# A change to a kernel

A Trainium2 kernel in raw Bass. Each change is traced through the code before it is run; then its result is given, and at the end why.

## The inputs

The reference program's inputs, by name, type and shape:

~~~text
x: float32 [8, 64, 128]
ctx_768: float32 [8, 1601, 96]
mask_BxS2_bk0: bool [8, 1601]
mask_BxS_bf1: bool [8, 64]
mask_BxS2_bf1: bool [8, 1601]
L0_xattn_ln_x_g: float32 [96]
L0_xattn_ln_x_b: float32 [96]
L0_xattn_ln_l_g: float32 [128]
L0_xattn_ln_l_b: float32 [128]
L0_xattn_qn_g: float32 [64]
L0_xattn_kn_g: float32 [64]
L0_xattn_Wq: float32 [128, 128]
L0_xattn_Wkv: float32 [256, 96]
L0_xattn_Wlkv: float32 [256, 128]
L0_xattn_Wo: float32 [128, 128]
L0_xattn_bo: float32 [128]
L0_attn_ln_weight: float32 [128]
L0_attn_ln_bias: float32 [128]
L0_attn_k_weight: float32 [512, 128]
L0_attn_q_weight: float32 [512, 128]
L0_attn_bias: float32 [128]
L0_ffn_clip_x: float32 [1]
L0_ffn_clip_down: float32 [1]
L0_ffn_w_gate: float32 [352, 128]
L0_ffn_w_up: float32 [352, 128]
L0_ffn_w_down: float32 [128, 352]
L1_xattn_Wq: float32 [128, 1024]
L1_xattn_Wk: float32 [96, 1024]
L1_xattn_Wv: float32 [96, 1024]
L1_xattn_Wo: float32 [1024, 128]
L1_xattn_bo: float32 [128]
L1_attn_w_q: float32 [16, 64, 128]
L1_attn_w_k: float32 [16, 64, 128]
L1_attn_w_v: float32 [16, 64, 128]
L1_attn_w_o: float32 [128, 1024]
L1_ffn_Wg: float32 [8, 128, 512]
L1_ffn_Wu: float32 [8, 128, 512]
L1_ffn_Wd: float32 [8, 512, 128]
L2_xattn_w_q: float32 [128, 1024]
L2_xattn_w_k: float32 [96, 1024]
L2_xattn_w_v: float32 [96, 1024]
L2_xattn_w_out: float32 [1024, 128]
L2_xattn_b_out: float32 [128]
L2_attn_qkv_w: float32 [384, 128]
L2_attn_qkv_b: float32 [384]
L2_attn_proj_w: float32 [128, 128]
L2_attn_proj_b: float32 [128]
L2_ffn_weight: float32 [128, 128]
L3_xattn_Wq: float32 [128, 128]
L3_xattn_Wk: float32 [96, 128]
L3_xattn_Wv: float32 [96, 128]
L3_xattn_W_film_in: float32 [128, 256]
L3_xattn_b_film_in: float32 [256]
L3_xattn_W_film_out: float32 [128, 256]
L3_xattn_b_film_out: float32 [256]
L3_xattn_g_norm_in: float32 [128]
L3_xattn_b_norm_in: float32 [128]
L3_xattn_g_norm_out: float32 [128]
L3_xattn_b_norm_out: float32 [128]
L3_xattn_g_ffn: float32 [128]
L3_xattn_b_ffn: float32 [128]
L3_xattn_W1: float32 [128, 512]
L3_xattn_b1: float32 [512]
L3_xattn_W2: float32 [512, 128]
L3_xattn_b2: float32 [128]
L3_xattn_log_dt: float32 [128]
L3_xattn_A_re: float32 [128, 64]
L3_xattn_A_im: float32 [128, 64]
L3_xattn_C_re: float32 [128, 64]
L3_xattn_C_im: float32 [128, 64]
L3_xattn_D_skip: float32 [128]
L3_xattn_mod_gate: float32 []
L3_attn_Wq: float32 [128, 128]
L3_attn_Wk: float32 [128, 128]
L3_attn_Wv: float32 [128, 128]
L3_attn_Wo: float32 [128, 128]
L3_attn_compressibility: float32 [16, 1, 1]
L3_attn_phase_threshold: float32 [16, 1, 1]
L3_ffn_W_router: float32 [128, 8]
L3_ffn_b_router: float32 [8]
L3_ffn_W1: float32 [8, 128, 512]
L3_ffn_b1: float32 [8, 512]
L3_ffn_W2: float32 [8, 512, 128]
L3_ffn_b2: float32 [8, 128]
~~~

## The kernel

This version passes the check below. Parts that the changes do not touch are left out, as marked.

~~~python
from contextlib import ExitStack
import concourse.bass as bass
import concourse.mybir as mybir
F32 = mybir.dt.float32
BF16 = mybir.dt.bfloat16
U8 = mybir.dt.uint8
ALU = mybir.AluOpType
ACT = mybir.ActivationFunctionType
AX = mybir.AxisListType
P = 128
B, S, D = 8, 64, 128
NK, DC = 1601, 96
TOK = B * S
NT = TOK // P
NCH = (NK + P - 1) // P
FULL = NK // P
LASTK = NK - FULL * P
BANK = 512
NEG = -1.0e30
# ... lines 20 to 25 left out
        self.sem, self.base = sem, 0
    def __call__(self, n):
        return self.base + n
class View(Flag):
    def __init__(self, flag, total):
        self.sem, self.base = flag.sem, flag.base
# ... lines 32 to 34 left out
        self.eng, self.sem, self.n = eng, sem, 0
# ... lines 36 to 39 left out
class Arena:
    def __init__(self, tile, cols):
        self.tile, self.cols, self.at = tile, cols, 0
    def take(self, cols, dt=F32):
        n = cols if dt == F32 else (cols + 1) // 2
        a = self.tile[:, self.at:self.at + n]
        self.at += n
        assert self.at <= self.cols, (self.at, self.cols)
        if dt != F32:
            a = a.bitcast(dt)
        return a
class G:
    pass
def flags(g, **totals):
    made = {}
    for name, total in totals.items():
        if name not in g.flag:
            g.flag[name] = Flag(g.new_sem(name))
        made[name] = View(g.flag[name], total)
    return made
def steps(g, f, **order):
    made = dict(f)
    for name, events in order.items():
        if name not in g.flag:
            g.flag[name] = Flag(g.new_sem(name))
# ... lines 65 to 67 left out
VEC_ROWS = [
# ... lines 69 to 77 left out
    ("l3x_skip", "L3_xattn_D_skip", 1, D), ("l3x_dt", "L3_xattn_log_dt", 1, D),
]
# ... lines 80 to 86 stand in the diff
        names[name] = n
        n += rows
    b1row = n
    n += 32
    nvec = n + 4
    g.col = lambda name, i=0, width=P: g.vcols[0:width, names[name] + i:names[name] + i + 1]
    g.moe_b1 = lambda e, c: g.vcols[:, b1row + 4 * e + c:b1row + 4 * e + c + 1]
# ... lines 94 to 101 stand in the diff
            e.dma_start(g.vrows[r:r + rows, 0:width], g.a[arg].rearrange("(r w) -> r w", w=width)).then_inc(f["vec_in"].sem, 16)
        e.dma_start(g.vrows[b1row:b1row + 32, :], g.a["L3_ffn_b1"].rearrange("e (c w) -> (e c) w", w=P)).then_inc(f["vec_in"].sem, 16)
        for i, arg in enumerate(("L0_xattn_qn_g", "L0_xattn_kn_g")):
# ... lines 105 to 110 stand in the diff
            e.dma_start(g.scal[:, 8 * i:8 * i + w], g.a[arg].partition_broadcast(P)).then_inc(f["bc_in"].sem, 16)
        e.dma_start(g.scal[:, 24:25], g.a["L3_xattn_mod_gate"].partition_broadcast(P)).then_inc(f["bc_in"].sem, 16)
        e.dma_start(g.scal[:, 32:48], g.a["L3_attn_compressibility"].rearrange("h a b -> (h a b)").partition_broadcast(P)).then_inc(f["bc_in"].sem, 16)
        e.dma_start(g.scal[:, 48:64], g.a["L3_attn_phase_threshold"].rearrange("h a b -> (h a b)").partition_broadcast(P)).then_inc(f["bc_in"].sem, 16)
        e.dma_start(g.tmask8[:, :], g.a["mask_BxS_bf1"].rearrange("b s -> (b s)").partition_broadcast(P)).then_inc(f["bc_in"].sem, 16)
# ... lines 116 to 123 stand in the diff
        ln(nc.gpsimd.memset(g.ident, 0.0))
        ln(nc.gpsimd.affine_select(out=g.ident, in_=g.ident, compare_op=ALU.not_equal, fill=1.0, base=0,
                                   pattern=[[-1, P]], channel_multiplier=1))
        ln(nc.gpsimd.memset(g.sel, 0.0))
        ln(nc.gpsimd.affine_select(out=g.sel, in_=g.sel, compare_op=ALU.not_equal, fill=1.0, base=0,
                                   pattern=[[-1, B], [0, P]], channel_multiplier=1))
        ln(nc.gpsimd.memset(g.ones, 1.0))
# ... lines 131 to 137 stand in the diff
        ln(nc.gpsimd.memset(g.mask_ca, 0.0))
        ln(nc.gpsimd.affine_select(out=g.mask_ca, in_=g.mask_ca, compare_op=ALU.is_ge, fill=NEG, base=0,
                                   pattern=[[-1, P]], channel_multiplier=1))
        ln(nc.gpsimd.memset(g.mask_ca[64:128, 0:64], NEG))
        ln(nc.gpsimd.memset(g.tri_mul, 8.0 ** -0.5))
        ln(nc.gpsimd.affine_select(out=g.tri_mul, in_=g.tri_mul, compare_op=ALU.is_ge, fill=0.0, base=0,
                                   pattern=[[-1, P]], channel_multiplier=1))
        ln(nc.gpsimd.memset(g.tri_add, 0.0))
        ln(nc.gpsimd.affine_select(out=g.tri_add, in_=g.tri_add, compare_op=ALU.is_ge, fill=-10000.0, base=0,
                                   pattern=[[-1, P]], channel_multiplier=1))
        ln(nc.gpsimd.memset(g.head_of, 1.0))
        ln(nc.gpsimd.affine_select(out=g.head_of, in_=g.head_of, compare_op=ALU.is_ge, fill=0.0, base=0,
                                   pattern=[[-8, 16]], channel_multiplier=1))
        ln(nc.gpsimd.affine_select(out=g.head_of, in_=g.head_of, compare_op=ALU.is_ge, fill=0.0, base=7,
                                   pattern=[[8, 16]], channel_multiplier=-1))
        ln(nc.gpsimd.memset(g.before, 1.0))
        ln(nc.gpsimd.affine_select(out=g.before, in_=g.before, compare_op=ALU.is_gt, fill=0.0, base=0,
                                   pattern=[[1, 8], [-1, 8]], channel_multiplier=0))
        ln(nc.gpsimd.tensor_tensor(g.fold, g.ident[:, 0:64], g.ident[:, 64:128], ALU.add))
        ln(nc.gpsimd.memset(g.cT_hi[96:97, :, :], 1.0))
        ln(nc.gpsimd.memset(g.cT_lo[96:97, :, :], 0.0))
        ln(nc.gpsimd.memset(g.cr_hi[:, :, :, 96:97], 1.0))
        ln(nc.gpsimd.memset(g.cr_lo[:, :, :, 96:97], 0.0))
# ... lines 161 to 191 stand in the diff
    turned = 0 if out_T is None else 1
    f = flags(g, ln_var=1, ln_std=1, ln_rows=1, ln_T=turned, ln_ready=turned)
    def dve(e):
        nc, ln = g.nc, g.link["dve"]
# ... lines 196 to 216 left out
    def act(e):
        e.wait_ge(f["ln_var"].sem, f["ln_var"](1))
        g.link["act"](g.nc.scalar.activation(g.sd, g.ve, ACT.Ln))
        g.nc.scalar.activation(g.rstd, g.sd, ACT.Exp, scale=-0.5).then_inc(f["ln_std"].sem, 1)
    def pe(e):
        if out_T is None:
            return
        e.wait_ge(f["ln_rows"].sem, f["ln_rows"](1))
        for t in range(NT):
            i = g.nc.tensor.transpose(g.ps[:, bank, P * t:P * t + P], out_rows[:, t, :], g.ident)
        i.then_inc(f["ln_T"].sem, 1)
    return dict(dve=dve, act=act, pe=pe, ready=f["ln_ready"], f=f)
def add_back(g, yT, yT_flag, bank=7):
    f = flags(g, back_T=1, x_done=1)
    def pe(e):
        e.wait_ge(yT_flag.sem, yT_flag(1))
        for t in range(NT):
            i = g.nc.tensor.transpose(g.ps[:, bank, P * t:P * t + P], yT[:, P * t:P * t + P], g.ident)
        i.then_inc(f["back_T"].sem, 1)
# ... lines 236 to 239 left out
    return dict(pe=pe, dve=dve, x_done=f["x_done"])
# ... lines 241 to 246 left out
    return dict(dve=dve, x_done=f["x_done"])
def layer_l0_cross(g):
# ... lines 249 to 253 left out
    raw = [a.take(NCH * DC).rearrange("p (c d) -> p c d", d=DC) for a in (tmp, spare)]
# ... lines 255 to 268 left out
    qsq, qinv, yT = ksq[:, 0:TOK], kinv[:, 0:TOK], xnT[:, 0:TOK]
    Qbd = pre.take(B * P).rearrange("p (b n) -> p b n", b=B)
    diag = tmp.take(P)
    mx, nmx, z, zi = (tmp.take(B) for _ in range(4))
    qfac = tmp.take(1)
    wT = pre.take(6 * P)
# ... lines 275 to 277 left out
    A = g.ps[:, 0:4, :].rearrange("p a n -> p (a n)")
    Bk = g.ps[:, 4:8, :].rearrange("p a n -> p (a n)")
    wqT, woT, wlkT, wlvT = (wT[:, P * i:P * i + P] for i in range(4))
    wkT, wvT = wT[0:DC, 4 * P:5 * P], wT[0:DC, 5 * P:6 * P]
    ln1 = layernorm(g, g.x, lat)
    ln2 = layernorm(g, lat, lat2, out_T=lT, gain=g.col("l0x_gl"), shift=g.col("l0x_bl"))
# ... lines 284 to 287 left out
    f = steps(g, f, rows_T="l0_wT", products="q_mm q_ss l0_y", dve_step="l0_w_ready q_max q_ready l0_yT", act_step="q_sq q_inv")
    back = add_back(g, yT, f["l0_yT"])
    raw_in = [f["raw_in0"], f["raw_in1"]]
    HALF = 8
    def load(e):
        a = g.a
# ... lines 294 to 328 stand in the diff
            ln(v.tensor_copy(g.cr_hi[:, b, :, 0:DC], r))
            v.tensor_tensor(g.cr_lo[:, b, :, 0:DC], r, g.cr_hi[:, b, :, 0:DC], ALU.subtract)
            for c in range(NCH):
                i = v.bn_stats(cst[:, 6 * c:6 * c + 6], r[:, c, :])
            ln(i)
            for c in range(NCH):
                i = v.bn_aggr(cmv[:, 2 * c:2 * c + 2], cst[:, 6 * c:6 * c + 6])
# ... lines 336 to 341 stand in the diff
            v.tensor_tensor(g.cT_lo[0:DC, b, :], A[0:DC, 0:NK], g.cT_hi[0:DC, b, :], ALU.subtract)
            e.wait_ge(f["c_std"].sem, f["c_std"](b + 1))
# ... lines 344 to 347 left out
        def key_squares(b):
            e.wait_ge(f["k_ss"].sem, f["k_ss"](b + 1))
            v.tensor_scalar(kinv, A[:, 0:NKL], 64.0e-16, None, ALU.max).then_inc(f["k_max"].sem, 1)
# ... lines 351 to 357 left out
        def inverse_sum(b):
            e.wait_ge(f["l0_p"].sem, f["l0_p"](b + 1))
            ln(v.reciprocal(zi[:, b:b + 1], z[:, b:b + 1]))
            v.tensor_scalar(diag, g.ident, zi[:, b:b + 1], None, ALU.mult).then_inc(f["l0_diag"].sem, 1)
        def probs_T(b):
            e.wait_ge(f["l0_pt"].sem, f["l0_pt"](b + 1))
            v.tensor_copy(PT[:, HALF:FULL, :], Bk[:, HALF * P:FULL * P].rearrange("p (c n) -> p c n", n=P))
            v.tensor_copy(PT[0:LASTK, FULL, :], Bk[0:LASTK, FULL * P:FULL * P + P])
            v.tensor_copy(PT[0:S, NCH, :], Bk[0:S, NCH * P:NCH * P + P]).then_inc(f["l0_pt_d"].sem, 1)
        def out_heads(b):
            e.wait_ge(f["l0_o"].sem, f["l0_o"](b + 1))
            for h in range(2):
# ... lines 370 to 378 stand in the diff
            more = b + 1 < B
# ... lines 380 to 387 left out
            if b + 2 < B:
                split_rows(b + 2)
# ... lines 390 to 392 left out
        v.tensor_scalar(yT, Bk[:, 0:TOK], g.col("l0x_bo"), None, ALU.add).then_inc(f["l0_yT"].sem, 1)
        back["dve"](e)
# ... lines 395 to 400 stand in the diff
        e.wait_ge(f["q_max"].sem, f["q_max"](1))
        g.link["act"](s.activation(qsq, qinv, ACT.Ln))
        s.activation(qinv, qsq, ACT.Exp, scale=-0.5).then_inc(f["q_inv"].sem, 1)
        def context_T(b):
            e.wait_ge(f["cT_mm"].sem, f["cT_mm"](b + 1))
            s.activation(g.cT_hi[0:DC, b, :], A[0:DC, 0:NK], ACT.Copy).then_inc(f["cT_hi"].sem, 1)
# ... lines 407 to 410 left out
        def gains(b):
            e.wait_ge(f["xh_T"].sem, f["xh_T"](b + 1))
            s.activation(xnT[0:DC, :], A[0:DC, 0:NK], ACT.Identity, bias=g.col("l0x_bx", 0, DC),
                         scale=g.col("l0x_gx", 0, DC)).then_inc(f["xn_ready"].sem, 1)
        def squares(b):
            e.wait_ge(f["k_mm"].sem, f["k_mm"](b + 1))
            s.activation(ksq, A[:, 0:NKL], ACT.Square)
            s.activation(knT, A[:, 0:NKL], ACT.Copy).then_inc(f["k_sq"].sem, 1)
# ... lines 419 to 422 left out
        def values(b):
# ... lines 424 to 426 left out
            s.activation(V[0:S, NCH, :], Bk[0:S, NCH * P:NCH * P + P], ACT.Copy).then_inc(f["v_ready"].sem, 1)
        def probs(b):
            e.wait_ge(f["l0_max"].sem, f["l0_max"](b + 1))
            s.activation(prob, Bk[:, 0:NKL], ACT.Exp, bias=nmx[:, b:b + 1], accum_out=z[:, b:b + 1]).then_inc(f["l0_p"].sem, 1)
        def probs_T(b):
            e.wait_ge(f["l0_pt"].sem, f["l0_pt"](b + 1))
            s.activation(PT[:, 0:HALF, :], Bk[:, 0:HALF * P].rearrange("p (c n) -> p c n", n=P), ACT.Copy).then_inc(f["l0_pt_a"].sem, 1)
# ... lines 434 to 440 left out
        for b in range(B):
# ... lines 442 to 452 left out
            if b + 2 < B:
# ... lines 454 to 464 stand in the diff
        e.wait_ge(ln2["ready"].sem, ln2["ready"](1))
        t.matmul(A[:, 0:TOK], wqT, lT, start=True, stop=True).then_inc(f["q_mm"].sem, 1)
        e.wait_ge(f["q_sq"].sem, f["q_sq"](1))
        t.matmul(Bk[:, 0:TOK], g.blk, qsq, start=True, stop=True).then_inc(f["q_ss"].sem, 1)
        e.wait_ge(f["q_ready"].sem, f["q_ready"](1))
        e.wait_ge(g.flag["masks"].sem, 1)
        def transposed(b, done):
            for c in range(NCH):
                n = P if c < FULL else LASTK
                i = t.transpose(A[0:DC, P * c:P * c + n], raw[b % 2][0:n, c, :], g.ident[0:n, 0:n])
            i.then_inc(done.sem, 1)
        def context_T(b):
            e.wait_ge(raw_in[b % 2].sem, raw_in[b % 2](32 * (b // 2 + 1)))
# ... lines 478 to 483 left out
        def keys(b):
# ... lines 485 to 487 left out
            t.matmul(A[:, NK:NKL], wlkT, lT[:, S * b:S * b + S], start=True, stop=True).then_inc(f["k_mm"].sem, 1)
# ... lines 489 to 494 left out
        def values(b):
            if b:
                e.wait_ge(f["l0_o_sb"].sem, f["l0_o_sb"](b))
            for c in range(NCH):
                n = P if c < FULL else LASTK
                t.matmul(Bk[0:n, P * c:P * c + P], xnT[0:DC, P * c:P * c + n], wvT, start=True, stop=True)
            t.matmul(Bk[0:S, P * NCH:P * NCH + P], lT[:, S * b:S * b + S], wlvT, start=True, stop=True).then_inc(f["v_mm"].sem, 1)
        def scores(b):
            e.wait_ge(f["k_ready"].sem, f["k_ready"](b + 1))
            e.wait_ge(f["v_ready"].sem, f["v_ready"](b + 1))
            for a, n in KSPAN:
                t.matmul(Bk[:, a:a + n], Qbd[:, b, :], knT[:, a:a + n], start=True, stop=False)
                t.matmul(Bk[:, a:a + n], g.sel[:, b, :], g.kmask[0:8, 0, a:a + n], start=False, stop=True)
            t.matmul(Bk[:, NK:NKL], Qbd[:, b, :], knT[:, NK:NKL], start=True, stop=True).then_inc(f["l0_s"].sem, 1)
# ... lines 509 to 541 left out
        e.wait_ge(f["l0_o_sb"].sem, f["l0_o_sb"](B))
        t.matmul(Bk[:, 0:TOK], woT, oT, start=True, stop=True).then_inc(f["l0_y"].sem, 1)
# ... lines 544 to 550 stand in the diff
def layer_l0_cosine(g):
    nc = g.nc
    tmp = g.temps()
    NI = 4
    w = g.slot[1]
# ... lines 556 to 566 left out
    A = g.ps[:, 0:4, :].rearrange("p a n -> p (a n)")
    ln1 = layernorm(g, g.x, g.xn)
    ln2 = layernorm(g, g.xn, g.xn, eps=1e-12)
# ... lines 570 to 572 left out
    def load(e):
        for dst, name in ((kw, "L0_attn_k_weight"), (qw, "L0_attn_q_weight")):
            e.dma_start(dst, g.a[name].rearrange("(c p) d -> p c d", p=P)).then_inc(f["a0_w_in"].sem, 16)
    def l2rows(e, src, ss, sq, flag):
        ln, v = g.link["dve"], nc.vector
        ln(v.tensor_tensor(sq, src, src, ALU.mult))
# ... lines 579 to 584 stand in the diff
        e.wait_ge(f["a0_kstd"].sem, f["a0_kstd"](1))
        ln(v.reciprocal(kin, ksd))
# ... lines 587 to 608 left out
        v.tensor_scalar(c, A, -1.0 + 1e-6, 1.0 - 1e-6, ALU.max, ALU.min).then_inc(f["a0_clip"].sem, 1)
# ... lines 610 to 626 left out
                                       op0=ALU.mult, op1=ALU.add)
        ln(i)
# ... lines 629 to 634 stand in the diff
        ln1["act"](e)
        ln2["act"](e)
        e.wait_ge(f["a0_ss"].sem, f["a0_ss"](1))
        s.activation(sd, ss, ACT.Sqrt).then_inc(f["a0_std"].sem, 1)
        e.wait_ge(f["a0_clip"].sem, f["a0_clip"](1))
        ln(s.activation(a, c, ACT.Square))
        ln(s.activation(t, a, ACT.Ln, scale=-1.0, bias=1.0))
        ln(s.activation(t, t, ACT.Exp, scale=0.5))
        ln(s.activation(a, t, ACT.Ln, bias=1.0))
        s.activation(a, a, ACT.Exp, scale=-1.0).then_inc(f["a0_den"].sem, 1)
        e.wait_ge(f["a0_ratio"].sem, f["a0_ratio"](1))
        s.activation(a, c, ACT.Arctan).then_inc(f["a0_angle"].sem, 1)
        e.wait_ge(f["a0_angle"].sem, f["a0_angle"](1))
        ln(s.activation(c, a, ACT.Square, scale=2.0 / PI, bias=g.half))
        ln(s.activation(c, c, ACT.Square))
        s.activation(c, c, ACT.Square).then_inc(f["a0_p8"].sem, 1)
# ... lines 651 to 656 stand in the diff
            i = m.transpose(g.ps[:, 4, P * j:P * j + P], kn[:, j, :], g.ident)
        i.then_inc(f["a0_KT"].sem, 1)
        ln1["pe"](e)
        ln2["pe"](e)
        e.wait_ge(f["a0_rows"].sem, f["a0_rows"](1))
        for j in range(NT):
            i = m.transpose(g.ps[:, 5, P * j:P * j + P], rows[:, j, :], g.ident)
        i.then_inc(f["a0_QT"].sem, 1)
        e.wait_ge(f["a0_QT_sb"].sem, f["a0_QT_sb"](1))
        e.wait_ge(f["a0_KT_sb"].sem, f["a0_KT_sb"](1))
        for j in range(NI):
            i = m.matmul(g.ps[:, j, :], KT[:, P * j:P * j + P], QT, start=True, stop=True)
        i.then_inc(f["a0_s"].sem, 1)
        e.wait_ge(f["a0_B"].sem, f["a0_B"](1))
        for j in range(NT):
            for c_ in range(NI):
                i = m.matmul(g.ps[:, 6, P * j:P * j + P], t[:, TOK * c_ + P * j:TOK * c_ + P * j + P], qw[:, c_, :],
                             start=c_ == 0, stop=c_ == NI - 1)
        i.then_inc(f["a0_X"].sem, 1)
    return dict(load=load, sp=nothing, dve=dve, act=act, pe=pe, pool=nothing)
def nothing(e):
    pass
def global_max(g, src, n, dst, bank):
    f = flags(g, max_in=1, max_T=1, max_row=1, max_all=1)
    fin, fT, frow, fall = f["max_in"], f["max_T"], f["max_row"], f["max_all"]
    def pe(e):
        e.wait_ge(fin.sem, fin(1))
        g.nc.tensor.transpose(g.ps[0:1, bank, 0:n], src[0:n, :], g.ident[0:n, 0:n]).then_inc(fT.sem, 1)
        e.wait_ge(frow.sem, frow(1))
        g.nc.tensor.matmul(g.ps[:, bank, 128:129], g.ones[0:1, :], g.one_max, start=True, stop=True).then_inc(fall.sem, 1)
# ... lines 687 to 691 left out
    return dict(pe=pe, dve=dve, ready=fin)
def layer_l0_quant_ffn(g):
# ... lines 694 to 710 left out
    ln1 = layernorm(g, g.x, g.xn)
# ... lines 712 to 717 left out
    def load(e):
# ... lines 719 to 723 left out
        ln = g.link["dve"]
# ... lines 725 to 731 left out
        ln, v = g.link["dve"], nc.vector
# ... lines 733 to 741 left out
        ln(v.tensor_reduce(iwd, wd, AX.X, ALU.max, apply_absolute_value=True))
# ... lines 743 to 778 left out
    def act(e):
        s = nc.scalar
        e.wait_ge(g.flag["x_done"].sem, 2)
        s.activation(sg2, g.scal[:, 0:16:8], ACT.Exp, scale=-1.0).then_inc(f["f0_sig_e"].sem, 1)
        ln1["act"](e)
        e.wait_ge(f["f0_gu"].sem, f["f0_gu"](1))
        e.wait_ge(f["f0_scale"].sem, f["f0_scale"](1))
        for c in range(NI):
            i = s.activation(sg[:, c, :], g.ps[0:IC, c, :], ACT.Silu, scale=sgx[:, c:c + 1])
        i.then_inc(f["f0_silu"].sem, 1)
# ... lines 789 to 814 left out
    return dict(load=load, sp=nothing, dve=dve, act=act, pe=pe, pool=nothing)
def start_layer(g, e, layer):
    e.wait_ge(g.flag["x_done"].sem, layer)
def cross_attention(g, layer, slot, names):
# ... lines 819 to 844 left out
    wT = [pcn[:, (P + 2 * DC) * i:(P + 2 * DC) * (i + 1)] for i in range(2)]
    pcnh, pcnl = (tmp.take(R, BF16) for _ in range(2))
    yT = tmp.take(TOK)
    ln1 = layernorm(g, g.x, g.xn, out_T=g.xnT)
# ... lines 849 to 857 left out
    UNITS = {3: 5, 4: 5, 5: 5, 6: 5, 7: 4, 8: 4, 9: 4}
    assert sum(UNITS.values()) == 4 * NR
    def load(e):
# ... lines 861 to 865 left out
    def sp(e):
# ... lines 867 to 872 left out
        ln = g.link["pool"]
# ... lines 874 to 885 left out
    def act(e):
        s, ln = nc.scalar, g.link["act"]
        start_layer(g, e, layer)
        ln1["act"](e)
        for j in range(PAIRS):
# ... lines 891 to 893 left out
            s.activation(wT[j % 2], g.ps[:, j % 2, 0:P + 2 * DC], ACT.Copy).then_inc(f["x_wT_sb"].sem, 1)
# ... lines 895 to 923 left out
        v, ln = nc.vector, g.link["dve"]
# ... lines 925 to 989 left out
    def pe(e):
# ... lines 991 to 993 left out
        def transposes(j):
# ... lines 995 to 998 left out
            t.transpose(g.ps[:, j % 2, P + DC:P + 2 * DC], wv[:, P * j:P * j + P], g.ident[0:DC, 0:DC]).then_inc(f["x_wT"].sem, 1)
# ... lines 1000 to 1034 left out
        def max_T(b):
            e.wait_ge(f["x_m"].sem, f["x_m"](b + 1))
            t.transpose(MX[0:NR, 0:P], m, g.ident).then_inc(f["x_mT"].sem, 1)
# ... lines 1038 to 1072 left out
        for b in range(B):
            e.wait_ge(f["x_m_in"].sem, f["x_m_in"](16 * (b + 1)))
            for c in range(NCH):
# ... lines 1076 to 1079 left out
                first = sum(UNITS.get(i, 0) for i in range(c))
# ... lines 1081 to 1110 left out
    return dict(load=load, sp=sp, dve=dve, act=act, pe=pe, pool=pool)
# ... lines 1112 to 1159 left out
        v, ln = nc.vector, g.link["dve"]
# ... lines 1161 to 1188 left out
        s, ln = nc.scalar, g.link["act"]
# ... lines 1190 to 1220 left out
    return dict(pe=pe, dve=dve, act=act, pool=pool, out=f["s_out"], f=f, KG=KG)
def layer_l1_self(g):
# ... lines 1223 to 1234 left out
    ln1 = layernorm(g, g.x, g.xn, out_T=g.xnT)
# ... lines 1236 to 1267 left out
    add = add_rows(g, 4, last)
    def load(e):
# ... lines 1270 to 1273 left out
    def pe(e):
        t = nc.tensor
        start_layer(g, e, 4)
        e.wait_ge(f["l1_w_in"].sem, f["l1_w_in"](64))
        for j in range(PAIRS):
            if j >= 2:
                e.wait_ge(f["x_wT_sb"].sem, f["x_wT_sb"](j - 1))
            t.transpose(g.ps[:, j % 2, 0:P], wo[:, P * j:P * j + P], g.ident).then_inc(f["x_wT"].sem, 1)
            e.wait_ge(f["x_wT_sb"].sem, f["x_wT_sb"](j + 1))
            if j >= 2:
                e.wait_ge(f["x_GN_sb"].sem, f["x_GN_sb"](j - 1))
            for o in range(2):
                r = slice(DH * o, DH * o + DH)
                bank = g.ps[:, 2 + 2 * (j % 2) + o, :]
                t.matmul(bank[:, 0:P], wq[r, j, :], wk[r, j, :], start=True, stop=True)
                i = t.matmul(bank[:, P:2 * P], wv[r, j, :], woT[j % 2][r, :], start=True, stop=True)
            i.then_inc(f["x_GN"].sem, 1)
        ln1["pe"](e)
        e.wait_ge(ln1["ready"].sem, ln1["ready"](1))
        e.wait_ge(f["x_GN_sb"].sem, f["x_GN_sb"](PAIRS))
        core["pe"](e)
    def act(e):
        start_layer(g, e, 4)
        for j in range(PAIRS):
            e.wait_ge(f["x_wT"].sem, f["x_wT"](j + 1))
            if j >= 2:
                e.wait_ge(f["x_GN"].sem, f["x_GN"](j - 1))
            nc.scalar.activation(woT[j % 2], g.ps[:, j % 2, 0:P], ACT.Copy).then_inc(f["x_wT_sb"].sem, 1)
        ln1["act"](e)
        core["act"](e)
# ... lines 1304 to 1318 left out
    return dict(load=load, sp=nothing, dve=dve, act=act, pe=pe, pool=pool)
def layer_l1_moe(g):
# ... lines 1321 to 1329 left out
    ln1 = layernorm(g, g.x, g.xn, out_T=g.xnT)
# ... lines 1331 to 1344 left out
    def load(e):
        wait_slot(g, e, 5)
        load_pair(e, 0)
    def sp(e):
# ... lines 1349 to 1354 left out
    def pe(e):
        t = nc.tensor
        ln1["pe"](e)
        e.wait_ge(ln1["ready"].sem, ln1["ready"](1))
        for k in range(K + 2):
            if k < K:
                x, c = divmod(k, FC)
                wg, wu, _ = views(x)
                if x % 2 == 0 and c == 0:
                    e.wait_ge(arrived[x // 2].sem, arrived[x // 2](96))
                if k >= 2:
                    e.wait_ge(f["m_act"].sem, f["m_act"](k - 1))
                t.matmul(g.ps[:, k % 2, :], wg[:, P * c:P * c + P], g.xnT, start=True, stop=True).then_inc(f["m_gate"].sem, 1)
                if k >= 2:
                    e.wait_ge(f["m_h"].sem, f["m_h"](k - 1))
                t.matmul(g.ps[:, 2 + k % 2, :], wu[:, P * c:P * c + P], g.xnT, start=True, stop=True).then_inc(f["m_up"].sem, 1)
            if k >= 2:
                q = k - 2
                x, c = divmod(q, FC)
                e.wait_ge(f["m_h"].sem, f["m_h"](q + 1))
                t.matmul(g.ps[:, 4, :], views(x)[2][:, c, :], hb[q % 3], start=q == 0, stop=q == K - 1).then_inc(f["m_y"].sem, 1)
        back["pe"](e)
    def act(e):
        start_layer(g, e, 5)
        s4["act"](e)
        table(g)
        ln1["act"](e)
        for k in range(K):
            e.wait_ge(f["m_gate"].sem, f["m_gate"](k + 1))
            if k >= 2:
                e.wait_ge(f["m_h"].sem, f["m_h"](k - 1))
            nc.scalar.activation(sg[k % 2], g.ps[:, k % 2, :], ACT.Silu).then_inc(f["m_act"].sem, 1)
# ... lines 1387 to 1402 left out
    return dict(own_loads_first=True, load=load, sp=sp, dve=dve, act=act, pe=pe, pool=pool)
# ... lines 1404 to 1420 left out
    def act(e):
        s, ln = nc.scalar, g.link["act"]
        s.activation(g.s4dt, g.col("l3x_dt"), ACT.Exp).then_inc(f["s4_dt"].sem, 1)
        e.wait_ge(f["s4_arg"].sem, f["s4_arg"](1))
        s.activation(q["er"], q["re"], ACT.Exp)
        s.activation(q["sn"], q["r1"], ACT.Sin)
        s.activation(q["cs"], q["r2"], ACT.Sin).then_inc(f["s4_trig"].sem, 1)
# ... lines 1428 to 1430 left out
        ln(v.scalar_tensor_tensor(out=q["t2"], in0=q["t1"], scalar=-6.28125, in1=src, op0=ALU.mult, op1=ALU.add))
        ln(v.scalar_tensor_tensor(out=q["t2"], in0=q["t1"], scalar=-(2.0 * PI - 6.28125), in1=q["t2"], op0=ALU.mult, op1=ALU.add))
# ... lines 1433 to 1435 left out
        v, ln = nc.vector, g.link["dve"]
# ... lines 1437 to 1466 left out
        p, ln = nc.gpsimd, g.link["pool"]
# ... lines 1468 to 1493 left out
        v, ln = nc.vector, g.link["dve"]
# ... lines 1495 to 1499 left out
    return dict(act=act, dve=dve, pool=pool, dve_end=dve_end)
def layer_l2_cross(g):
    return cross_attention(g, 6, 0, ("L2_xattn_w_q", "L2_xattn_w_k", "L2_xattn_w_v", "L2_xattn_w_out", "l2x_bo"))
def narrow_self(g, layer, slot, load_weights, w_count, soft, bias):
# ... lines 1504 to 1507 left out
    wT = tmp.take(4 * P)
# ... lines 1509 to 1514 left out
    ln1 = layernorm(g, g.x, g.xn, out_T=g.xnT)
# ... lines 1516 to 1536 left out
    def load(e):
        wait_slot(g, e, layer)
        load_weights(e, w, w_in)
    def pe(e):
        t = nc.tensor
        start_layer(g, e, layer)
        e.wait_ge(w_in.sem, w_in(16 * w_count))
        for i in range(4):
            m = t.transpose(g.ps[:, 0, P * i:P * i + P], w[:, P * i:P * i + P], g.ident)
        m.then_inc(f["n_wT"].sem, 1)
        ln1["pe"](e)
        e.wait_ge(ln1["ready"].sem, ln1["ready"](1))
        e.wait_ge(f["n_wT_sb"].sem, f["n_wT_sb"](1))
        t.matmul(g.ps[:, 1, :], wT[:, 0:P], g.xnT, start=True, stop=True).then_inc(f["n_q"].sem, 1)
        t.matmul(g.ps[:, 2, :], wT[:, P:2 * P], g.xnT, start=True, stop=True).then_inc(f["n_k"].sem, 1)
        for j in range(NT):
            m = t.matmul(g.ps[:, 3, P * j:P * j + P], g.xnT[:, P * j:P * j + P], wT[:, 2 * P:3 * P], start=True, stop=True)
        m.then_inc(f["n_v"].sem, 1)
        e.wait_ge(f["n_v_sb"].sem, f["n_v_sb"](1))
        core["pe"](e)
        e.wait_ge(f["n_rows"].sem, f["n_rows"](1))
        for j in range(NT):
            m = t.transpose(g.ps[:, 5, P * j:P * j + P], orow[:, P * j:P * j + P], g.ident)
        m.then_inc(f["n_oT"].sem, 1)
        e.wait_ge(f["n_oT_sb"].sem, f["n_oT_sb"](1))
        t.matmul(g.ps[:, 6, :], wT[:, 3 * P:4 * P], oT, start=True, stop=True).then_inc(f["n_y"].sem, 1)
        back["pe"](e)
    def act(e):
        s, ln = nc.scalar, g.link["act"]
        start_layer(g, e, layer)
        if soft is None:
            e.wait_ge(f["n_tau0"].sem, f["n_tau0"](1))
            ln(s.activation(sp2, sp1, ACT.Exp, scale=-1.0))
            s.activation(sp2, sp2, ACT.Ln, bias=1.0).then_inc(f["n_tau1"].sem, 1)
        ln1["act"](e)
        core["act"](e)
    def dve(e):
        v, ln = nc.vector, g.link["dve"]
# ... lines 1575 to 1584 left out
        v.tensor_copy(wT, g.ps[:, 0, :]).then_inc(f["n_wT_sb"].sem, 1)
# ... lines 1586 to 1616 left out
    return dict(load=load, sp=nothing, dve=dve, act=act, pe=pe, pool=pool)
# ... lines 1618 to 1622 left out
def layer_l2_quant(g):
# ... lines 1624 to 1630 left out
    ln1 = layernorm(g, g.x, g.xn)
    f = flags(g, l2f_w_in=16, x_done=1)
    f = steps(g, f, products="t_sum t_y", rows_ready="t_abs t_wq t_rows", rows_T="t_wqT t_aT", T_ready="t_T_sb")
    def load(e):
# ... lines 1635 to 1637 left out
        v, ln = nc.vector, g.link["dve"]
        e.wait_ge(f["l2f_w_in"].sem, f["l2f_w_in"](16))
        v.tensor_reduce(asum, w, AX.X, ALU.add, apply_absolute_value=True).then_inc(f["t_abs"].sem, 1)
# ... lines 1641 to 1667 left out
    def act(e):
        ln1["act"](e)
    def pe(e):
        t = nc.tensor
        e.wait_ge(f["t_abs"].sem, f["t_abs"](1))
        t.matmul(g.ps[:, 0, 0:1], g.ones, asum, start=True, stop=True).then_inc(f["t_sum"].sem, 1)
        e.wait_ge(f["t_wq"].sem, f["t_wq"](1))
        t.transpose(g.ps[:, 1, 0:P], w, g.ident).then_inc(f["t_wqT"].sem, 1)
        ln1["pe"](e)
        e.wait_ge(f["t_rows"].sem, f["t_rows"](1))
        for j in range(NT):
            i = t.transpose(g.ps[:, 2, P * j:P * j + P], g.xn[:, j, :], g.ident)
        i.then_inc(f["t_aT"].sem, 1)
        e.wait_ge(f["t_T_sb"].sem, f["t_T_sb"](1))
        for j in range(NT):
            i = t.matmul(g.ps[:, 3, P * j:P * j + P], aqT[:, P * j:P * j + P], wqT, start=True, stop=True)
        i.then_inc(f["t_y"].sem, 1)
    return dict(load=load, sp=nothing, dve=dve, act=act, pe=pe, pool=nothing)
def layer_l3_cross(g):
# ... lines 1687 to 1702 left out
    wT = pre.take(2 * P)
# ... lines 1704 to 1718 left out
    ln1 = layernorm(g, g.x, g.xn, out_T=g.xnT)
    xin = work[0][:, 0:TOK].rearrange("p (t d) -> p t d", d=D)
    ln2 = layernorm(g, g.xn, xin, out_T=xiT, gain=g.col("l3x_gi"), shift=g.col("l3x_bi"))
# ... lines 1722 to 1728 left out
    def load(e):
# ... lines 1730 to 1733 left out
    def pe(e):
# ... lines 1735 to 1738 left out
        t.transpose(g.ps[:, 4, P:P + DC], wk, g.ident[0:DC, 0:DC]).then_inc(f["k_wT"].sem, 1)
# ... lines 1740 to 1802 left out
        for c, flag in enumerate((f["k_h0"], f["k_h1"], f["k_h2"], f["k_h3"])):
            t.matmul(g.ps[:, c, :], w1[:, P * c:P * c + P], hT, start=True, stop=True).then_inc(flag.sem, 1)
# ... lines 1805 to 1812 left out
    def act(e):
        s, ln = nc.scalar, g.link["act"]
# ... lines 1815 to 1821 left out
        def copy(k):
# ... lines 1823 to 1826 left out
            s.activation(sc[k % 2], SB[:, 0:NK], ACT.Copy).then_inc(f["k_copied"].sem, 1)
        def aT_high(b):
# ... lines 1829 to 1832 left out
            s.activation(aTh[0:LASTK, FULL * S:NCH * S], AT[0:LASTK, FULL * S:NCH * S], ACT.Copy).then_inc(f["k_aT_hi"].sem, 1)
# ... lines 1834 to 1850 left out
        for c, flag in enumerate((f["k_h0"], f["k_h1"], f["k_h2"], f["k_h3"])):
            e.wait_ge(flag.sem, flag(1))
# ... lines 1853 to 1856 left out
    def dve(e):
        v, ln = nc.vector, g.link["dve"]
        e.wait_ge(f["k_wT"].sem, f["k_wT"](1))
        v.tensor_copy(wT[:, 0:P + DC], g.ps[:, 4, 0:P + DC]).then_inc(f["k_wT_sb"].sem, 1)
# ... lines 1861 to 1906 left out
        v.tensor_tensor(ctT, g.ps[:, 7, :], g.tmask, ALU.mult).then_inc(f["k_ct_sb"].sem, 1)
# ... lines 1908 to 1947 left out
    return dict(load=load, sp=nothing, dve=dve, act=act, pe=pe, pool=pool)
# ... lines 1949 to 1953 left out
def layer_l3_moe(g):
# ... lines 1955 to 1968 left out
    ln1 = layernorm(g, g.x, g.xn, out_T=g.xnT)
# ... lines 1970 to 1980 left out
    def load(e):
        wait_slot(g, e, 11)
        load_four(e, 0)
    def sp(e):
# ... lines 1985 to 2024 left out
    def act(e):
        s = nc.scalar
        start_layer(g, e, 11)
        ln1["act"](e)
        def relu(k):
            x, c = divmod(k, FC)
            e.wait_ge(f["m_gate"].sem, f["m_gate"](k + 1))
            if x >= 2:
                e.wait_ge(f["m_y"].sem, f["m_y"](x - 1))
            s.activation(hb[k % 8], g.ps[:, k % 2, :], ACT.Relu, bias=g.moe_b1(x, c)).then_inc(f["m_act"].sem, 1)
        e.wait_ge(f["r_shift"].sem, f["r_shift"](1))
        s.activation(ew, ga, ACT.Exp).then_inc(f["r_exp"].sem, 1)
        for k in range(K):
            relu(k)
    def dve(e):
        v, ln = nc.vector, g.link["dve"]
# ... lines 2041 to 2071 left out
    return dict(own_loads_first=True, load=load, sp=sp, dve=dve, act=act, pe=pe, pool=nothing)
LAYERS = [layer_l0_cross,layer_l0_cosine,layer_l0_quant_ffn,layer_l1_cross,layer_l1_self,layer_l1_moe,layer_l2_cross,layer_l2_self,layer_l2_quant,layer_l3_cross,layer_l3_self,layer_l3_moe]
ROOM = 11300
def build(nc, args, out, layers=12):
    g = G()
    g.nc, g.a = nc, args
    with ExitStack() as ctx:
# ... lines 2079 to 2081 left out
        g.flag = {}
# ... lines 2083 to 2089 left out
        g.slot = [slots[:, i, :] for i in range(2)]
        g.vrows = sb("vector_rows", [P, P])[:, :]
        g.vcols = sb("vector_cols", [P, P])[:, :]
# ... lines 2093 to 2095 left out
        g.tmask8 = sb("token_mask_bytes", [P, TOK], U8)[:, :]
        g.tmask = sb("token_mask", [P, TOK], BF16)[:, :]
        g.kmask = sb("key_mask_terms", [8, 2, NK], BF16)
        g.b2moe = sb("moe_b2", [8, D])
        g.ident = sb("ident", [P, P])[:, :]
        g.ones = sb("ones", [P, P])[:, :]
        g.blk = sb("blk", [P, P])[:, :]
# ... lines 2103 to 2106 left out
        g.neg_blk = sb("neg_blk", [P, P])[:, :]
# ... lines 2108 to 2116 left out
        g.before = sb("before", [P, 8, 8])[:, :, :]
# ... lines 2118 to 2122 left out
        g.s4_sem = g.new_sem("s4d_in_loaded")
        g.half = sb("half", [P, 1])[:, :]
# ... lines 2125 to 2132 stand in the diff
        out_done = g.new_sem("out_done")
        stages = [stage_setup(g)] + [LAYERS[i](g) for i in range(layers)]
# ... lines 2135 to 2142 stand in the diff
                    if i + 1 < len(stages):
                        stages[i + 1]["load"](sp)
                    if "own_loads_first" not in stages[i]:
                        stages[i]["sp"](sp)
                sp.wait_ge(g.flag["x_done"].sem, layers)
                sp.dma_start(out.rearrange("b s d -> (b s) d").rearrange("(t p) d -> p t d", p=P), g.x[:, :, :]).then_inc(out_done, 16)
                sp.wait_ge(out_done, 16)
# ... lines 2150 to 2192 left out
~~~

## The check

Each version is built for the chip and then run in the instruction-level simulator with its race detector on. The run must end, and the outputs must be finite and agree with the reference within bounds. A version can fail by a data race, a semaphore race, a deadlock, NaN or inf, wrong values, a read of memory that it has not written, or a refusal by the build. The simulator fills memory that was never written with NaN and refuses most reads of bytes that still belong to an earlier tile.

## Change 1, to the kernel above

~~~diff
--- before.py
+++ after.py
@@ -80,7 +80,7 @@
 BCAST = [("l0a_w", "L0_attn_ln_weight"), ("l0a_b", "L0_attn_ln_bias"), ("l0a_bias", "L0_attn_bias"),
          ("l3x_go", "L3_xattn_g_norm_out"), ("l3x_bo", "L3_xattn_b_norm_out")]
 def stage_setup(g):
-    f = flags(g, zeros=1, consts=1, x_in=16, vec_in=16 * (len(VEC_ROWS) + 6), vecs_T=1, vecs=1, bc_in=16 * (len(BCAST) + 4 + 4),
+    f = flags(g, zeros=1, consts=1, late_consts=1, x_in=16, vec_in=16 * (len(VEC_ROWS) + 6), vecs_T=1, vecs=1, bc_in=16 * (len(BCAST) + 4 + 4),
               mask_in=32, masks=1, vec_zero=1)
     names, n = {}, 0
     for name, _, rows, _ in VEC_ROWS:
@@ -94,8 +94,9 @@
     qg = n
     g.qn_col = g.vcols[:, qg:qg + 1]
     g.kn_col = g.vcols[:, qg + 1:qg + 2]
+    def first(e):
+        e.dma_start(g.x[:, :, :], g.a["x"].rearrange("b s d -> (b s) d").rearrange("(t p) d -> p t d", p=P)).then_inc(f["x_in"].sem, 16)
     def sp(e):
-        e.dma_start(g.x[:, :, :], g.a["x"].rearrange("b s d -> (b s) d").rearrange("(t p) d -> p t d", p=P)).then_inc(f["x_in"].sem, 16)
         e.wait_ge(f["vec_zero"].sem, f["vec_zero"](1))
         for name, arg, rows, width in VEC_ROWS:
             r = names[name]
@@ -105,6 +106,8 @@
             for h in range(2):
                 e.dma_start(g.vrows[qg + i:qg + i + 1, 64 * h:64 * h + 64], g.a[arg].rearrange("(r w) -> r w", r=1)).then_inc(f["vec_in"].sem, 16)
         e.dma_start(g.vrows[qg + 2:qg + 3, :], g.a["L3_xattn_g_norm_out"].rearrange("(r w) -> r w", r=1)).then_inc(f["vec_in"].sem, 16)
+        e.dma_start(g.m8[0:8, 0, :], g.a["mask_BxS2_bk0"]).then_inc(f["mask_in"].sem, 16)
+        e.dma_start(g.m8[0:8, 1, :], g.a["mask_BxS2_bf1"]).then_inc(f["mask_in"].sem, 16)
         for i, (name, arg) in enumerate(BCAST):
             e.dma_start(g.bc[:, i, :], g.a[arg].partition_broadcast(P)).then_inc(f["bc_in"].sem, 16)
         for i, (arg, w) in enumerate((("L0_ffn_clip_x", 1), ("L0_ffn_clip_down", 1), ("L3_ffn_b_router", 8))):
@@ -116,8 +119,6 @@
         e.dma_start(g.b2moe[0:8, :], g.a["L3_ffn_b2"]).then_inc(f["bc_in"].sem, 16)
         for i, name in enumerate(("A_re", "A_im", "C_re", "C_im")):
             e.dma_start(g.s4in[:, S * i:S * i + S], g.a["L3_xattn_" + name]).then_inc(g.s4_sem, 16)
-        e.dma_start(g.m8[0:8, 0, :], g.a["mask_BxS2_bk0"]).then_inc(f["mask_in"].sem, 16)
-        e.dma_start(g.m8[0:8, 1, :], g.a["mask_BxS2_bf1"]).then_inc(f["mask_in"].sem, 16)
     def pool(e):
         ln = g.link["pool"]
         nc = g.nc
@@ -131,7 +132,8 @@
         ln(nc.gpsimd.memset(g.half, 0.5))
         ln(nc.gpsimd.memset(g.blk, 0.0))
         ln(nc.gpsimd.memset(g.blk[0:64, 0:64], 1.0))
-        ln(nc.gpsimd.memset(g.blk[64:128, 64:128], 1.0))
+        nc.gpsimd.memset(g.blk[64:128, 64:128], 1.0).then_inc(f["consts"].sem, 1)
+        e.wait_ge(f["consts"].sem, f["consts"](1))
         ln(nc.gpsimd.memset(g.mask_bd, 0.0))
         ln(nc.gpsimd.memset(g.mask_bd[0:64, 64:128], NEG))
         ln(nc.gpsimd.memset(g.mask_bd[64:128, 0:64], NEG))
@@ -161,31 +163,30 @@
         ln(nc.gpsimd.memset(g.neg_blk[0:64, 0:64], -1.0))
         ln(nc.gpsimd.memset(g.neg_blk[64:128, 64:128], -1.0))
         ln(nc.gpsimd.memset(g.neg_blk[0:64, 64:128], 0.0))
-        nc.gpsimd.memset(g.neg_blk[64:128, 0:64], 0.0).then_inc(f["consts"].sem, 1)
+        nc.gpsimd.memset(g.neg_blk[64:128, 0:64], 0.0).then_inc(f["late_consts"].sem, 1)
     def dve(e):
         nc = g.nc
         ln = g.link["dve"]
         nc.vector.memset(g.vrows, 0.0).then_inc(f["vec_zero"].sem, 1)
+        e.wait_ge(f["x_in"].sem, f["x_in"](16))
+    def dve_vectors(e):
         e.wait_ge(f["vecs_T"].sem, f["vecs_T"](1))
-        nc.vector.tensor_copy(g.vcols[:, 0:nvec], g.ps[:, 7, 0:nvec]).then_inc(f["vecs"].sem, 1)
+        g.nc.vector.tensor_copy(g.vcols[:, 0:nvec], g.ps[:, 7, 0:nvec]).then_inc(f["vecs"].sem, 1)
         e.wait_ge(f["vecs"].sem, f["vecs"](1))
+    def dve_masks(e):
+        v = g.nc.vector
         e.wait_ge(f["consts"].sem, f["consts"](1))
         e.wait_ge(f["mask_in"].sem, f["mask_in"](32))
-        ln(nc.vector.tensor_copy(g.mtmp[0:8, :, :], g.m8[0:8, :, :]))
-        nc.vector.tensor_scalar(g.kmask[0:8, :, :], g.mtmp[0:8, :, :], -1.0, -NEG, ALU.add, ALU.mult).then_inc(f["masks"].sem, 1)
+        g.link["dve"](v.tensor_copy(g.mtmp[0:8, :, :], g.m8[0:8, :, :]))
+        v.tensor_scalar(g.kmask[0:8, :, :], g.mtmp[0:8, :, :], -1.0, -NEG, ALU.add, ALU.mult).then_inc(f["masks"].sem, 1)
+    def pe_vectors(e):
+        e.wait_ge(f["vec_in"].sem, f["vec_in"](16 * (len(VEC_ROWS) + 6)))
+        g.nc.tensor.transpose(g.ps[:, 7, 0:nvec], g.vrows[0:nvec, :], g.ident[0:nvec, 0:nvec]).then_inc(f["vecs_T"].sem, 1)
+    def wait_rest(e):
+        e.wait_ge(f["late_consts"].sem, f["late_consts"](1))
         e.wait_ge(f["bc_in"].sem, f["bc_in"](16 * (len(BCAST) + 8)))
-        ln(nc.vector.tensor_copy(g.tmask, g.tmask8))
-        e.wait_ge(f["x_in"].sem, f["x_in"](16))
-    def pe(e):
-        nc = g.nc
-        e.wait_ge(f["consts"].sem, f["consts"](1))
-        e.wait_ge(f["vec_in"].sem, f["vec_in"](16 * (len(VEC_ROWS) + 6)))
-        nc.tensor.transpose(g.ps[:, 7, 0:nvec], g.vrows[0:nvec, :], g.ident[0:nvec, 0:nvec]).then_inc(f["vecs_T"].sem, 1)
-    def act(e):
-        e.wait_ge(f["consts"].sem, f["consts"](1))
-        e.wait_ge(f["vecs"].sem, f["vecs"](1))
-        e.wait_ge(f["bc_in"].sem, f["bc_in"](16 * (len(BCAST) + 8)))
-    return dict(load=nothing, sp=sp, pool=pool, dve=dve, pe=pe, act=act)
+    g.dve_vectors, g.dve_masks, g.pe_vectors, g.wait_rest = dve_vectors, dve_masks, pe_vectors, wait_rest
+    return dict(first=first, load=nothing, sp=sp, pool=pool, dve=dve, pe=nothing, act=nothing)
 def table(g):
     g.nc.scalar.preload_act_table_set("natural_log_exp_and_others")
 def layernorm(g, src, out_rows, eps=1e-5, out_T=None, gain=None, shift=None, bank=7):
@@ -294,35 +295,21 @@
         for dst, src in ((wq, a["L0_xattn_Wq"]), (wo, a["L0_xattn_Wo"]), (wlk, a["L0_xattn_Wlkv"][0:P, :]),
                          (wlv, a["L0_xattn_Wlkv"][P:2 * P, :]), (wk, a["L0_xattn_Wkv"][0:P, :]), (wv, a["L0_xattn_Wkv"][P:2 * P, :])):
             e.dma_start(dst, src).then_inc(f["l0_w_in"].sem, 16)
+    def fetch(e, b):
+        r, q = raw[b % 2], raw_in[b % 2]
+        e.dma_start(r[:, 0:FULL, :], g.a["ctx_768"][b, 0:FULL * P, :].rearrange("(c p) d -> p c d", p=P)).then_inc(q.sem, 16)
+        e.dma_start(r[0:LASTK, FULL, :], g.a["ctx_768"][b, FULL * P:NK, :]).then_inc(q.sem, 16)
+    def early(e):
+        e.wait_ge(f["raw_zero"].sem, f["raw_zero"](1))
+        fetch(e, 0)
     def sp(e):
-        e.wait_ge(f["raw_zero"].sem, f["raw_zero"](1))
-        for b in range(B):
-            if b >= 2:
-                e.wait_ge(f["xh_T"].sem, f["xh_T"](b - 1))
-            r, q = raw[b % 2], raw_in[b % 2]
-            e.dma_start(r[:, 0:FULL, :], g.a["ctx_768"][b, 0:FULL * P, :].rearrange("(c p) d -> p c d", p=P)).then_inc(q.sem, 16)
-            e.dma_start(r[0:LASTK, FULL, :], g.a["ctx_768"][b, FULL * P:NK, :]).then_inc(q.sem, 16)
+        fetch(e, 1)
+        for b in range(2, B):
+            e.wait_ge(f["xh_T"].sem, f["xh_T"](b - 1))
+            fetch(e, b)
     def dve(e):
         ln = g.link["dve"]
         v = nc.vector
-        v.memset(raw[0][:, FULL, :], 0.0)
-        v.memset(raw[1][:, FULL, :], 0.0).then_inc(f["raw_zero"].sem, 1)
-        ln(v.memset(Qbd, 0.0))
-        ln(v.tensor_scalar(qfac, g.qn_col, g.kn_col, 8.0, ALU.mult, ALU.mult))
-        e.wait_ge(f["l0_wT"].sem, f["l0_wT"](1))
-        v.tensor_copy(wT[:, 0:4 * P], A[:, 0:4 * P])
-        v.tensor_copy(wT[0:DC, 4 * P:6 * P], A[0:DC, 4 * P:6 * P]).then_inc(f["l0_w_ready"].sem, 1)
-        ln1["dve"](e)
-        ln2["dve"](e)
-        e.wait_ge(f["q_ss"].sem, f["q_ss"](1))
-        v.tensor_scalar(qinv, Bk[:, 0:TOK], 64.0e-16, None, ALU.max).then_inc(f["q_max"].sem, 1)
-        e.wait_ge(f["q_inv"].sem, f["q_inv"](1))
-        for h in range(2):
-            r = slice(64 * h, 64 * h + 64)
-            i = v.scalar_tensor_tensor(out=Qbd[r, :, 64 * h:64 * h + 64], in0=A[r, 0:TOK].rearrange("p (b s) -> p b s", b=B),
-                                       scalar=qfac[r, :], in1=qinv[r, :].rearrange("p (b s) -> p b s", b=B),
-                                       op0=ALU.mult, op1=ALU.mult)
-        i.then_inc(f["q_ready"].sem, 1)
         def split_rows(b):
             r = raw[b % 2]
             e.wait_ge(raw_in[b % 2].sem, raw_in[b % 2](32 * (b // 2 + 1)))
@@ -336,6 +323,26 @@
             ln(i)
             mv = cmv.rearrange("p (c two) -> p c two", two=2)
             v.tensor_scalar(cve, mv[:, :, 1], 1e-5, None, ALU.add).then_inc(f["c_var"].sem, 1)
+        v.memset(raw[0][:, FULL, :], 0.0)
+        v.memset(raw[1][:, FULL, :], 0.0).then_inc(f["raw_zero"].sem, 1)
+        ln(v.memset(Qbd, 0.0))
+        ln1["dve"](e)
+        e.wait_ge(f["l0_wT"].sem, f["l0_wT"](1))
+        v.tensor_copy(wT[:, 0:4 * P], A[:, 0:4 * P])
+        v.tensor_copy(wT[0:DC, 4 * P:6 * P], A[0:DC, 4 * P:6 * P]).then_inc(f["l0_w_ready"].sem, 1)
+        split_rows(0)
+        g.dve_vectors(e)
+        ln(v.tensor_scalar(qfac, g.qn_col, g.kn_col, 8.0, ALU.mult, ALU.mult))
+        ln2["dve"](e)
+        e.wait_ge(f["q_ss"].sem, f["q_ss"](1))
+        v.tensor_scalar(qinv, Bk[:, 0:TOK], 64.0e-16, None, ALU.max).then_inc(f["q_max"].sem, 1)
+        e.wait_ge(f["q_inv"].sem, f["q_inv"](1))
+        for h in range(2):
+            r = slice(64 * h, 64 * h + 64)
+            i = v.scalar_tensor_tensor(out=Qbd[r, :, 64 * h:64 * h + 64], in0=A[r, 0:TOK].rearrange("p (b s) -> p b s", b=B),
+                                       scalar=qfac[r, :], in1=qinv[r, :].rearrange("p (b s) -> p b s", b=B),
+                                       op0=ALU.mult, op1=ALU.mult)
+        i.then_inc(f["q_ready"].sem, 1)
         def norm_rows(b):
             r = raw[b % 2]
             e.wait_ge(f["cT_hi"].sem, f["cT_hi"](b + 1))
@@ -370,9 +377,9 @@
                 q = slice(64 * h, 64 * h + 64)
                 i = v.tensor_copy(oT[q, S * b:S * b + S], Bk[q, 64 * h:64 * h + 64])
             i.then_inc(f["l0_o_sb"].sem, 1)
-        split_rows(0)
         norm_rows(0)
         key_squares(0)
+        g.dve_masks(e)
         split_rows(1)
         keys(0)
         for b in range(B):
@@ -395,6 +402,7 @@
     def act(e):
         s = nc.scalar
         ln1["act"](e)
+        e.wait_ge(g.flag["vecs"].sem, 1)
         ln2["act"](e)
         e.wait_ge(f["q_mm"].sem, f["q_mm"](1))
         s.activation(qsq, A[:, 0:TOK], ACT.Square).then_inc(f["q_sq"].sem, 1)
@@ -454,11 +462,13 @@
                 row_std(b + 2)
     def pe(e):
         t = nc.tensor
+        e.wait_ge(g.flag["consts"].sem, 1)
         e.wait_ge(f["l0_w_in"].sem, f["l0_w_in"](96))
         for i, m in enumerate((wq, wo, wlk, wlv)):
             t.transpose(A[:, P * i:P * i + P], m, g.ident)
         t.transpose(A[0:DC, 4 * P:5 * P], wk, g.ident)
         t.transpose(A[0:DC, 5 * P:6 * P], wv, g.ident).then_inc(f["l0_wT"].sem, 1)
+        g.pe_vectors(e)
         ln1["pe"](e)
         ln2["pe"](e)
         e.wait_ge(f["l0_w_ready"].sem, f["l0_w_ready"](1))
@@ -544,7 +554,7 @@
         back["pe"](e)
     def pool(e):
         pass
-    return dict(load=load, sp=sp, dve=dve, act=act, pe=pe, pool=pool)
+    return dict(early=early, load=load, sp=sp, dve=dve, act=act, pe=pe, pool=pool)
 def wait_slot(g, e, layer):
     if layer >= 2:
         e.wait_ge(g.flag["x_done"].sem, layer - 1)
@@ -579,6 +589,8 @@
         ln(v.tensor_reduce(ss, sq, AX.X, ALU.add))
         v.tensor_scalar(ss, ss, 1e-24, None, ALU.max).then_inc(flag.sem, 1)
     def dve(e):
+        g.wait_rest(e)
+        nc.vector.tensor_copy(g.tmask, g.tmask8)
         ln, v = g.link["dve"], nc.vector
         e.wait_ge(f["a0_w_in"].sem, f["a0_w_in"](32))
         l2rows(e, kw, kss, sq, f["a0_kss"])
@@ -629,6 +641,7 @@
         v.tensor_tensor(g.x[:, :, :], g.x[:, :, :], rows, ALU.add).then_inc(f["x_done"].sem, 1)
         e.wait_ge(f["x_done"].sem, f["x_done"](1))
     def act(e):
+        g.wait_rest(e)
         s, ln = nc.scalar, g.link["act"]
         e.wait_ge(f["a0_kss"].sem, f["a0_kss"](1))
         s.activation(ksd, kss, ACT.Sqrt).then_inc(f["a0_kstd"].sem, 1)
@@ -651,6 +664,7 @@
         e.wait_ge(f["a0_xss"].sem, f["a0_xss"](1))
         s.activation(sd, ss, ACT.Sqrt).then_inc(f["a0_xstd"].sem, 1)
     def pe(e):
+        g.wait_rest(e)
         m = nc.tensor
         e.wait_ge(f["a0_krows"].sem, f["a0_krows"](1))
         for j in range(NT):
@@ -2125,8 +2139,9 @@
         g.pre = sb("folded_weights", [P, 4096])[:, :]
         g.ps = ctx.enter_context(nc.psum_tensor("banks", [P, 8, BANK], F32))
         room = sb("temporaries", [P, ROOM])
-        g.m8 = room[0:8, 2 * NK:2 * NK + (2 * NK + 3) // 4].bitcast(U8)[:, 0:2 * NK].rearrange("p (m k) -> p m k", m=2)
-        g.mtmp = room[0:8, 0:2 * NK].rearrange("p (m k) -> p m k", m=2)
+        early = Arena(g.slot[0][:, 8 * P:4096], 4096 - 8 * P)
+        g.m8 = early.take((2 * NK + 3) // 4).bitcast(U8)[0:8, 0:2 * NK].rearrange("p (m k) -> p m k", m=2)
+        g.mtmp = early.take(2 * NK, BF16)[0:8, :].rearrange("p (m k) -> p m k", m=2)
         g.temps = lambda: Arena(room, ROOM)
         chain = {n: g.new_sem(n + "_order") for n in ("dve", "act", "pool")}
         g.link = {}
@@ -2135,8 +2150,10 @@
         with nc.Block() as block:
             @block.sync
             def _(sp):
+                stages[0]["first"](sp)
+                stages[1]["load"](sp)
+                stages[1]["early"](sp)
                 stages[0]["sp"](sp)
-                stages[1]["load"](sp)
                 for i in range(1, len(stages)):
                     if "own_loads_first" in stages[i]:
                         stages[i]["sp"](sp)
~~~

### Trace

1. The hunks in order.
 - `flags`: adds `late_consts=1`.
 - setup `first`: the `x` load leaves `sp`.
 - setup `sp`: the two `m8` loads (`mask_in`, 32 in all) move ahead of the broadcasts.
 - setup `pool`: `consts` now rises at the last `g.blk` memset, followed by a Pool wait; the last `neg_blk` memset raises `late_consts`.
 - setup `dve`/`pe`/`act`: split into `dve_vectors`, `dve_masks`, `pe_vectors`, `wait_rest`. DVE keeps `vec_zero` and the `x_in` wait; PE and ACT do nothing in setup.
 - L0 cross loads: `fetch`, `early`, and an `sp` starting at batch 1.
 - L0 cross `dve`: `ln1` goes first, then the weight copies, `split_rows(0)`, `dve_vectors`, `qfac`, `ln2`. `dve_masks` goes after `key_squares(0)`.
 - L0 cross `act`: a `vecs` wait before `ln2`.
 - L0 cross `pe`: a `consts` wait, and `pe_vectors` (bank 7) after the weight transposes (A, banks 0-3).
 - L0 cosine: `wait_rest` on DVE, ACT and PE, and the `g.tmask` copy.
 - `build`: `m8` and `mtmp` move to `g.slot[0]` columns 1024 to 4095, with `mtmp` as BF16; SP order becomes first, load, early, setup `sp`.

2. SP order. `first` issues the `x` load and `load` issues the six weights (`l0_w_in` reaches 96). `early` waits `raw_zero` 1. DVE runs `memset(g.vrows)`, waits `x_in` 16 (already issued), then memsets both `raw` tails, so `raw_zero` rises. `sp` then waits `vec_zero`, which rose before that. There is no cycle here. `fetch(e, 1)` writes `raw[1]` after the same `raw_zero` wait; batches 2 to 7 keep `xh_T` waits of 1 to 6.

3. Pool. Every memset up to `g.blk[0:64, 0:64]` goes through `ln`; the last `blk` memset increments `consts` and Pool waits for it. `g.ident`, `g.sel`, `g.ones`, `g.half` and `g.blk` all precede that point. PE waits `consts` before its first use of `g.ident`. `g.blk` (for `q_ss`) and `g.sel` (for the scores) are covered by the same wait.

4. Do the late Pool writes meet DVE or ACT writes in L0 cross? Pool sets `cr_hi[:, :, :, 96:97]` while DVE writes `cr_hi[:, b, :, 0:DC]`, with DC 96: columns 0 to 95 against 96. ACT writes `cT_hi[0:DC]`, and Pool writes partition 96. The elements are disjoint. In the cosine layer, `wait_rest` puts DVE, ACT and PE behind `late_consts` and `bc_in`, which covers later readers of these buffers and of `g.bc`.

5. Vectors. PE: `l0_w_in` 96, six transposes, `l0_wT`, then `pe_vectors` on `vec_in`. DVE: `ln1`, waits `l0_wT`, copies the weights, and `split_rows(0)` waits `raw_in[0]` at 32, both parts of which were issued by `early`. Then `dve_vectors` waits `vecs_T`. PE reaches that without needing DVE beyond `vec_zero` and `raw_zero`. ACT waits `vecs` before `ln2`, so `g.col` reads follow the copy. `ln2`'s transposes into bank 7 wait for `ln_rows`, which DVE produces after its bank 7 read. This part runs on.

6. Masks arena. `m8` takes (3202+3)//4 = 801 columns and `mtmp` takes 3202 BF16, or 1601 columns: 2402 of 3072. Both are sliced to 8 rows. Mask values 0 and 1 are exact in BF16, so `(mtmp - 1) * 1e30` is unchanged. Whether `spare`, which holds `raw[1]`, lies in the same part of slot 0 is in the left-out lines 249 to 268; that stays open and is not counted. Nor can any aliasing of `cst` or `cmv` with `lat` be checked.

7. The query steps. PE: `ln2["ready"]`, then `q_mm`; ACT squares, `q_sq`; PE `q_ss`; DVE `q_max`; ACT `q_inv`; DVE `q_ready`. The `dve_step` order `l0_w_ready q_max q_ready l0_yT` still matches the issue order. After that PE executes `e.wait_ge(f["q_ready"].sem, f["q_ready"](1))`, and next `e.wait_ge(g.flag["masks"].sem, 1)`. That second line lies outside every hunk, so it is still in the new version.

8. Who raises `masks`, and can it happen by then? The only printed increment is `.then_inc(f["masks"].sem, 1)` on the `kmask` instruction, which has moved from setup into `dve_masks`. After `q_ready`, DVE issues `norm_rows(0)`, then `key_squares(0)`, then `g.dve_masks(e)`. So `masks` is 0 until DVE gets through the first two.

9. `norm_rows(0)` opens with `e.wait_ge(f["cT_hi"].sem, f["cT_hi"](b + 1))`, value 1. That is raised by ACT in `context_T(0)`, on the activation that reads `A[0:DC, 0:NK]`, and ACT first runs `e.wait_ge(f["cT_mm"].sem, f["cT_mm"](b + 1))`, also 1. The data in A come from PE's `transposed`, used by PE's `context_T`. Both are defined below the `masks` wait in PE's body, so no call of theirs can be issued before that wait.

10. Could PE have written the context transposes earlier? Its stream before the wait is fully printed: weight transposes, `pe_vectors`, `ln1["pe"]` (empty, as `out_T` is None), `ln2["pe"]`, the `l0_w_ready` wait, the `q_mm` matmul, the `q_ss` matmul. None raises `cT_mm`. The left-out body of PE's `context_T` cannot change this, being issued later in program order.

11. The second wait gives the same result: `key_squares(0)` waits `k_ss` 1, after key matmuls that PE also issues later. The cycle is PE on `masks`, DVE on `cT_hi`, ACT on `cT_mm`, PE. The Trainium skill describes engines as separate instruction streams synchronised only by semaphores, and its hang page lists an unsatisfiable set of semaphore waits as a cause of hangs. Nothing else feeds the three semaphores.

12. Remaining places. The cosine `g.tmask` copy has no link, but its printed reader comes many layers later. `wait_rest` on PE is satisfiable by itself. Neither is reached.

13. Weighing. The cycle in steps 7 to 11 holds on every schedule, at batch 0, before any attention score. The possible overlap in slot 0 rests on unseen lines and ranks below it. The forecast is that PE, DVE and ACT will stop on one another and the run will not end.

Verdict before the run: it deadlocks (chance of passing: 3 in 100).

### Result

The version deadlocked.

~~~text
DeadlockException: Deadlock detected!
simulate(): machine quiescent with 20 timeline(s) still parked — deadlock:
  core 0 I-112: parked on SemWait { wait: SyncWait { sync_type: semaphore, id: 130, ant_name: Some("xh_T"), wait_mode: sem_ge_imm, wait_value: Some(1), wait_reg: None }, receive_overhead_ns: 0 }
  core 0 I-12079: parked on SemWait { wait: SyncWait { sync_type: semaphore, id: 126, ant_name: Some("cT_hi"), wait_mode: sem_ge_imm, wait_value: Some(1), wait_reg: None }, receive_overhead_ns: 7 }
  core 0 I-16242: parked on SemWait { wait: SyncWait { sync_type: semaphore, id: 154, ant_name: Some("x_done"), wait_mode: sem_ge_imm, wait_value: Some(3), wait_reg: None }, receive_overhead_ns: 35 }
  core 0 I-284: parked on SemWait { wait: SyncWait { sync_type: semaphore, id: 114, ant_name: Some("masks"), wait_mode: sem_ge_imm, wait_value: Some(1), wait_reg: None }, receive_overhead_ns: 12 }
  core 0 I-9547: parked on SemWait { wait: SyncWait { sync_type: semaphore, id: 125, ant_name: Some("cT_mm"), wait_mode: sem_ge_imm, wait_value: Some(1), wait_reg: None }, receive_overhead_ns: 8 }
[cut]
~~~

## Trying a fix

Steps 8 to 10 found it: I-284 is parked on `masks` 1, I-12079 on `cT_hi` 1 and I-9547 on `cT_mm` 1. The wait belongs in `scores`, where `g.kmask` is read; `dve_masks` keeps its new place. The message is cut after these lines.

~~~diff
--- before.py
+++ after.py
@@ -478,5 +478,4 @@
         t.matmul(Bk[:, 0:TOK], g.blk, qsq, start=True, stop=True).then_inc(f["q_ss"].sem, 1)
         e.wait_ge(f["q_ready"].sem, f["q_ready"](1))
-        e.wait_ge(g.flag["masks"].sem, 1)
         def transposed(b, done):
             for c in range(NCH):
@@ -513,4 +512,5 @@
             e.wait_ge(f["k_ready"].sem, f["k_ready"](b + 1))
             e.wait_ge(f["v_ready"].sem, f["v_ready"](b + 1))
+            e.wait_ge(g.flag["masks"].sem, 1)
             for a, n in KSPAN:
                 t.matmul(Bk[:, a:a + n], Qbd[:, b, :], knT[:, a:a + n], start=True, stop=False)
~~~

PE can now issue the transposes and key matmuls of batch 0, so `norm_rows(0)` and `key_squares(0)` pass and DVE reaches `dve_masks`, whose inputs come from Pool and DMA alone. `scores` still waits for `masks` before it reads `g.kmask`, and later batches find the count at 1. The remaining risk is a second fault that the deadlock hid, likely an overlap of `m8` or `mtmp` in `g.slot[0]` with a buffer from left-out lines. Chance of passing: 83 in 100.

The patched version passed the check.

The pass confirms that the circle of waits is gone; the patched version was not run on a chip. The patch cures the fault and keeps `dve_masks` in its later place. From batch 1 on, the `masks` wait in `scores` is already met and adds no order. Calling `dve_masks` ahead of `norm_rows(0)` would also break the circle, but would take back part of the delay. The overlap in `g.slot[0]` that the forecast feared, a guess at left-out lines, raised no error.

## Why change 1 failed

The rule comes from the code: each engine runs its own stream in order, and a semaphore wait is met only by an increment that can be issued. In the passing kernel setup's `dve` raised `masks` before any layer code, which protected PE's early wait. A chip would hang too: the Trainium skill's page "Debugging Trainium Hangs" lists unsatisfiable semaphore waits as a cause.

The trace in hindsight. The forecast before the run was right, and steps 7 to 11 decided it. Step 10 holds as well: some lines of `layernorm` are left out, but its `pe` function is printed, as are the other PE functions that the step lists. Step 6 left open whether `m8` and `mtmp` share slot 0 with `raw[1]`, and whether `cst` or `cmv` alias `lat`; both rest on left-out lines. The deadlock does not settle them, but the patched version keeps the same arena and order and raised no error in the simulator. Step 12's unlinked `g.tmask` copy is also in the patched version.

To carry over. When a semaphore's increment moves later in one engine's stream, take every wait on it that the diff leaves in place and check that the increment's new predecessors do not need work issued behind that wait.
